# A change to a kernel

A Trainium2 kernel in Tile. Each change is traced through the code before it is run; then its result is given, and at the end why.

## The inputs

The reference program's inputs, by name, type and shape:

~~~text
x: float32 [4, 64, 64, 128]
L0_conv_cv1_w: float32 [64, 64]
L0_conv_cv1_g: float32 [64]
L0_conv_cv1_b: float32 [64]
L0_conv_in_proj_w: float32 [256, 64]
L0_conv_dw_w: float32 [3, 3, 1, 128]
L0_conv_dw_b: float32 [128]
L0_conv_x_proj_w: float32 [4, 36, 128]
L0_conv_dt_w: float32 [4, 128, 4]
L0_conv_dt_b: float32 [4, 128]
L0_conv_A_logs: float32 [512, 16]
L0_conv_Ds: float32 [512]
L0_conv_ln_g: float32 [128]
L0_conv_ln_b: float32 [128]
L0_conv_out_proj_w: float32 [64, 128]
L0_conv_cv2_w: float32 [64, 64]
L0_conv_cv2_g: float32 [64]
L0_conv_cv2_b: float32 [64]
L0_conv_bn0_g: float32 [64]
L0_conv_bn0_b: float32 [64]
L0_conv_c1_w: float32 [3, 3, 64, 64]
L0_conv_c1_b: float32 [64]
L0_conv_bn1_g: float32 [64]
L0_conv_bn1_b: float32 [64]
L0_conv_c2_w: float32 [3, 3, 64, 64]
L0_conv_c2_b: float32 [64]
L0_conv_bn2_g: float32 [64]
L0_conv_bn2_b: float32 [64]
L0_conv_c3_w: float32 [64, 64]
L0_conv_c3_b: float32 [64]
L0_conv_cv_w: float32 [64, 64]
L0_conv_cv_g: float32 [64]
L0_conv_cv_b: float32 [64]
L0_conv_cv3_w: float32 [128, 128]
L0_conv_cv3_g: float32 [128]
L0_conv_cv3_b: float32 [128]
L1_conv_ln1_w: float32 [128]
L1_conv_ln1_b: float32 [128]
L1_conv_in_proj_w: float32 [128, 512]
L1_conv_conv_w: float32 [256, 1, 3, 3]
L1_conv_conv_b: float32 [256]
L1_conv_x_proj_w: float32 [4, 40, 256]
L1_conv_dt_w: float32 [4, 256, 8]
L1_conv_dt_b: float32 [4, 256]
L1_conv_A_log: float32 [1024, 16]
L1_conv_Ds: float32 [1024]
L1_conv_onorm_w: float32 [256]
L1_conv_onorm_b: float32 [256]
L1_conv_out_proj_w: float32 [256, 128]
L1_conv_ln2_w: float32 [128]
L1_conv_ln2_b: float32 [128]
L1_conv_fc1_w: float32 [128, 512]
L1_conv_fc1_b: float32 [512]
L1_conv_fc2_w: float32 [512, 128]
L1_conv_fc2_b: float32 [128]
L2_conv_ln1_w: float32 [128]
L2_conv_ln1_b: float32 [128]
L2_conv_ln2_w: float32 [128]
L2_conv_ln2_b: float32 [128]
L2_conv_rel_pos: float32 [9, 8]
L2_conv_d_w1: float32 [392, 128]
L2_conv_d_b1: float32 [128]
L2_conv_d_w2: float32 [128, 1]
L2_conv_d_b2: float32 [1]
L2_conv_r_w1: float32 [392, 128]
L2_conv_r_b1: float32 [128]
L2_conv_r_w2: float32 [128, 1]
L2_conv_r_b2: float32 [1]
L2_conv_v_w: float32 [128, 128]
L2_conv_v_b: float32 [128]
L2_conv_o_w: float32 [128, 128]
L2_conv_o_b: float32 [128]
L2_conv_eml_gamma: float32 [1]
L2_conv_eml_lam: float32 [1]
L2_conv_eml_bias: float32 [1]
L3_conv_qkv_w: float32 [128, 384]
L3_conv_qkv_b: float32 [384]
L3_conv_proj_w: float32 [128, 128]
L3_conv_proj_b: float32 [128]
L3_conv_rpb: float32 [4, 13, 13]
L3_conv_g1_w: float32 [128, 64]
L3_conv_g1_b: float32 [64]
L3_conv_g2_w: float32 [64, 1]
L3_conv_g2_b: float32 [1]
~~~

## The kernel

This version passes the check below. Parts that the changes do not touch are left out, as marked.

~~~python
from contextlib import ExitStack
import numpy as np
import concourse.bass as bass
import concourse.tile as tile
from concourse import mybir
from concourse.masks import make_identity
F32 = mybir.dt.float32
BF16 = mybir.dt.bfloat16
AF = mybir.ActivationFunctionType
ALU = mybir.AluOpType
AX = mybir.AxisListType
PSUM = bass.MemoryType.PSUM
DRAM = bass.MemoryType.DRAM
P = 128
H = 64
HW = 64
L = HW * HW
T = 512
NCH = L // T
ROWS = T // HW
NS = 16
ND = 4
NG = 16
TS = 1024
HALVES = TS // T
NSTEP = L // TS
EPS = 1e-5
NEG = -1e30
RANKS = (4, 8)
TILES = (1, 2)
def image(t):
    return t.rearrange("p (r w) -> p r w", w=HW)
def chunk(c):
    return slice(c * T, (c + 1) * T)
class Consts:
    def __init__(self, tc, pool, d_gather, d_spread):
        nc = tc.nc
# ... lines 38 to 46 stand in the diff
        make_identity(nc, self.ident)
        self.ones128 = pool.tile([P, P], F32, name="ones128")
        nc.vector.memset(self.ones128, 1.0 / 128.0)
        self.cen128 = pool.tile([P, P], F32, name="cen128")
        nc.vector.tensor_sub(self.cen128, self.ident, self.ones128)
        self.cen256 = pool.tile([P, P], F32, name="cen256")
        self.neg256 = pool.tile([P, P], F32, name="neg256")
        nc.vector.memset(self.neg256, -1.0 / 256.0)
        nc.vector.tensor_add(self.cen256, self.ident, self.neg256)
        self.eps = pool.tile([P, 1], F32, name="eps")
        nc.vector.memset(self.eps, EPS)
class Counted:
    def __init__(self, engine, plan, kind):
        self.engine, self.plan, self.kind = engine, plan, kind
    def __getattr__(self, name):
        call = getattr(self.engine, name)
        kind = self.kind
        def counted(*args, **kw):
            out = kw.get("out", args[0] if args else None)
            if kind == "PE":
                lhs, rhs = args[1:3]
                us = (2.4e-3 if rhs.dtype == F32 else 1.0e-3) * columns(rhs) * columns(lhs) / P
            elif kind == "ACT":
# ... lines 70 to 77 left out
def columns(t):
    return int(np.prod(t.shape[1:]))
# ... lines 80 to 88 left out
        self.at = dict(PE=0.0, ACT=0.0, POOL=0.0)
# ... lines 90 to 99 left out
        self.at = dict(PE=0.0, ACT=0.0, POOL=0.0)
# ... lines 101 to 115 left out
        at = self.at
# ... lines 117 to 165 left out
class ScanWeights:
    def __init__(self, tc, C, pool, layer, d_xp, d_dtw, d_av):
        nc = tc.nc
        self.layer, self.nct, self.rank = layer, TILES[layer], RANKS[layer]
        nct, rank = self.nct, self.rank
        self.nc, self.pool, self.d_xp, self.d_dtw = nc, pool, d_xp, d_dtw
        n = ND * nct * NG
        av = pool.tile([P, n + 2 * ND * nct], F32, name=f"av{layer}")
        nc.sync.dma_start(out=av, in_=d_av)
        self.a = av[:, 0:n]
        nc.scalar.activation(self.a, self.a, AF.Exp)
        nc.vector.tensor_scalar_mul(self.a, self.a, -1.0)
        self.dtb = av[:, n : n + ND * nct].rearrange("p (k t) -> p k t", k=ND)
        ds = av[:, n + ND * nct :].rearrange("p (t k) -> p t k", t=nct)
        self.dsum = pool.tile([P, nct], F32, name=f"dsum{layer}")
        nc.vector.reduce_sum(self.dsum, ds, axis=AX.X)
        self.pick = pool.tile([P, P], F32, name=f"pick{layer}")
        one, two = (C.ident[:, i * H + rank + NS : i * H + rank + 2 * NS] for i in range(2))
        both = [P, NS, P // NS]
        nc.vector.tensor_add(
            self.pick.rearrange("p (n i) -> p n i", n=NS),
            one.unsqueeze(2).to_broadcast(both),
            two.unsqueeze(2).to_broadcast(both),
        )
    def load(self):
        nct, most = self.nct, max(TILES)
        tile = self.pool.tile([P, most * ND * (H + P)], F32, name="xpdt", tag="xpdt", bufs=1)
        self.xp = tile[:, 0 : nct * ND * H].rearrange("p (t k h) -> p t k h", t=nct, k=ND)
        at = most * ND * H
# ... lines 195 to 201 stand in the diff
        self.first = first
        self.x_done = False
        self.xc, self.xdd, self.prepared, self.states, self.y = [], {}, {}, {}, None
        self.steps = [
            (k, c) for k in range(ND) for c in (reversed(range(NSTEP)) if k >= 2 else range(NSTEP))
        ]
NU = ND * NSTEP * NG
AHEAD = 22
class Scans:
    def __init__(self, tc, C, pool, psum, dram, tasks, plan):
# ... lines 212 to 217 stand in the diff
    @staticmethod
    def view(t, k, c, part, parts):
        n = TS // parts
        at = c * TS + part * n
        if k % 2 == 0:
            return image(t[:, at : at + n])
        return t.rearrange("p (h w) -> p w h", w=HW)[:, at // HW : (at + n) // HW, :]
    def tile(self, name, bufs, tag=None, shape=(P, TS), dtype=F32):
        return self.pool.tile(list(shape), dtype, name=name, tag=tag or name, bufs=bufs)
    def bank(self):
        self.plan.holder = "prep"
        return self.psum.tile([P, T], F32, name="ms", tag="ms", bufs=1)
    def fetch(self, t):
        if t.first:
            t.xc = t.first.xc
            return
        self.plan.flush("side")
        t.xc = [self.pool.tile([P, L], F32, name=f"xc{i}", tag=f"xc{i}", bufs=1) for i in range(t.W.nct)]
        for c in range(NSTEP):
            for i, xc in enumerate(t.xc):
                cols = slice(c * TS, (c + 1) * TS)
                self.nc.sync.dma_start(out=xc[:, cols], in_=t.xcd[i][:, cols])
                yield
    def prepare(self, t, step):
        nc, W, half, post = self.plan, t.W, self.half, self.plan.post
        begin = self.plan.now
        k, c = t.steps[step]
        R = W.rank
# ... lines 246 to 252 stand in the diff
            )
            ps = self.bank()
            for ti in range(W.nct):
                for i in range(HALVES):
                    nc.tensor.matmul(
                        image(ps[i * H : (i + 1) * H, :]),
                        W.xp[:, ti, k, :],
                        self.view(t.xc[ti], k, c, i, HALVES),
                        start=ti == 0,
                        stop=ti == W.nct - 1,
                    )
                if ti + 1 < W.nct:
                    yield "PE ACT" if ti + 2 == W.nct else "PE"
            nc.scalar.copy(xd, ps)
            def store_xd():
                for i in range(HALVES):
                    nc.sync.dma_start(out=xdd[:, half(i)], in_=xd[i * H : i * H + rows, :])
            post("prep", store_xd)
            ready = max(self.plan.done, self.plan.now) + LANDING
            yield "PE ACT"
        else:
            xdd, ready = t.first.xdd[step], begin
            for i in range(HALVES):
                nc.sync.dma_start(out=xd[i * H : i * H + rows, :], in_=xdd[:, half(i)])
            yield "PE ACT", self.plan.now + LANDING
        out = t.prepared[step] = {"xd": xd}
        def repeat():
            out["B"] = self.tile("repB", 2)
            src = bass.AP(xdd.tensor, xdd.offset + R * TS, [[TS, NS], [0, 8], [1, TS]])
            nc.sync.dma_start(out=out["B"], in_=src)
        post("rep", repeat, max(begin + 5 * UNIT, ready))
        bias = W.dtb[:, k, t.ct : t.ct + 1]
        delta, low = self.tile("delta", 1), self.tile("low", 1)
        for i in range(HALVES):
# ... lines 287 to 294 stand in the diff
            nc.scalar.activation(low[:, half(i)], ps, AF.Abs, bias=bias)
            nc.scalar.activation(delta[:, half(i)], ps, AF.Relu, bias=bias)
            yield "PE ACT" if i + 1 < HALVES else "ACT"
        nc.scalar.activation(low, low, AF.Exp, scale=-1.0)
        yield "ACT"
        nc.scalar.activation(low, low, AF.Ln, bias=1.0)
        yield "POOL"
        nc.gpsimd.tensor_add(delta, delta, low)
        yield "ACT POOL"
        parts = self.tile("parts", 1, shape=(P, 3, TS), dtype=BF16)
        nc.scalar.copy(parts[:, 0, :], delta)
        nc.gpsimd.tensor_mul(image(low), image(delta), self.view(t.xc[t.ct], k, c, 0, 1))
        yield "POOL"
        t.x_done = step == len(t.steps) - 1
        dud = out["du"] = self.dram.tile([P, TS], F32, name="dud", tag="dud", bufs=3)
        post("prep", lambda: nc.sync.dma_start(out=dud, in_=low))
        nc.gpsimd.tensor_sub(delta, delta, parts[:, 0, :])
        yield "ACT"
        nc.scalar.copy(parts[:, 1, :], delta)
        yield "POOL"
# ... lines 315 to 321 stand in the diff
        for i in range(12):
            j, part = divmod(i, 3)
            post("rep", lambda part=part, j=j: own(part, j), begin + (9 + 0.7 * i) * UNIT)
        yield ""
    def unit(self, u):
        n, i = divmod(u, NU)
        step, g = divmod(i, NG)
        i, jj, j = g // 8, g % 8 // 2, g % 2
        j += 2 * i
        t = self.tasks[n]
        return t, step, jj, j, 4 * j + jj
    def load(self, u):
        t, step, jj, j, g = self.unit(u)
        if g == 0:
            self.plan.flush("prep")
        dud = t.prepared[step]["du"]
        dub = self.live["dub", u] = self.tile("dub", 5)
        src = bass.AP(dud.tensor, dud.offset + 8 * g * TS, [[0, NS], [TS, 8], [1, TS]])
        self.nc.sync.dma_start(out=dub, in_=src)
    def times_b(self, u):
        t, step, jj, j, g = self.unit(u)
        if u % 2 == 0:
            self.live["h", u // 2] = self.tile("h", 3, shape=(P, 2, TS))
        dbu = self.live["h", u // 2][:, u % 2, :]
        self.nc.gpsimd.tensor_mul(dbu, self.live.pop(("dub", u)), t.prepared[step]["B"])
    def decay(self, u):
        t, step, jj, j, g = self.unit(u)
        dp = t.prepared[step]["delta"]
        da = self.live["da", u] = self.psum.tile([P, TS], F32, name="da", tag="da", bufs=2)
        for i in range(HALVES):
            cols = self.half(i)
            self.nc.tensor.matmul(da[:, cols], self.C.spread[:, jj, :], dp[:, j, cols], start=True, stop=True)
        at = (t.steps[step][0] * t.W.nct + t.ct) * NG + g
        self.nc.scalar.activation(da, da, AF.Exp, scale=t.W.a[:, at : at + 1])
    def scan(self, u):
        nc = self.nc
        t, step, jj, j, g = self.unit(u)
        way = slice(None, None, -1) if t.steps[step][0] >= 2 else slice(None)
        da, pair = self.live.pop(("da", u)), self.live["h", u // 2]
        h = pair[:, u % 2, :]
        nc.vector.tensor_tensor_scan(
            h[:, way],
            da[:, way],
            h[:, way],
            0.0 if step % NSTEP == 0 else t.states[step - 1][:, u % NG : u % NG + 1],
            ALU.mult,
            ALU.add,
        )
        if u % 2:
            hc = self.live["hc", u // 2] = self.tile("hc", 2, shape=(P, 2, TS))
            nc.vector.tensor_mul(hc, pair, t.prepared[step]["C"].unsqueeze(1).to_broadcast([P, 2, TS]))
    def save(self, p):
        t, step, jj, j, g = self.unit(2 * p)
        pair = self.live.pop(("h", p))
        i = 2 * p % NG
        if i == 0:
            t.states[step] = self.tile("state", 2, shape=(P, NG))
        if step % NSTEP < NSTEP - 1:
            end = 0 if t.steps[step][0] >= 2 else TS - 1
            self.nc.scalar.copy(t.states[step][:, i : i + 2], pair[:, :, end])
# ... lines 382 to 390 stand in the diff
    @staticmethod
    def part(t, k, c, b):
        y = t[:, b * L // 2 : (b + 1) * L // 2]
        if k % 2 == 0:
            return y[:, c * T : (c + 1) * T]
        n = TS // HW
        return y.rearrange("p (r w) -> p w r", w=HW)[:, c * n : (c + 1) * n, :]
    @staticmethod
    def like_part(ps, k):
        return ps if k % 2 == 0 else ps.rearrange("p (w r) -> p w r", r=HW // 2)
    def sum_so_far(self, u):
        t, step, jj, j, g = self.unit(u)
        k, c = t.steps[step]
        b = u % NG // 8
        yps = self.live["yps"] = self.psum.tile([P, T], F32, name="yps", tag="yps", bufs=1)
        if k == 0:
            if step == 0 and b == 0:
                t.skip = self.tile("skip", 1, shape=(P, P))
                self.nc.vector.tensor_scalar_mul(t.skip, self.C.ident, t.W.dsum[:, t.ct : t.ct + 1])
            for i in range(HALVES):
                self.nc.tensor.matmul(
                    image(yps[i * H : (i + 1) * H, :]),
                    t.skip[:, b * H : (b + 1) * H],
                    self.view(t.xc[t.ct], k, c, i, HALVES),
# ... lines 415 to 417 left out
        else:
            self.nc.tensor.matmul(
                self.like_part(yps, k), self.C.ident, self.part(t.y, k, c, b), start=True, stop=False
            )
    def add_up(self, p):
        hc = self.live.pop(("hc", p))
        for v in range(2):
            t, step, jj, j, g = self.unit(2 * p + v)
            for i in range(HALVES):
                at = i * H + 32 * v
# ... lines 428 to 430 left out
                else:
                    rhs = hc[:, v, :].rearrange("p (r i l) -> p r i l", i=HALVES, l=ROWS)[:, :, i, :]
                    out = out.rearrange("p (r l) -> p r l", l=ROWS)
                self.nc.tensor.matmul(out, self.C.gather[jj], rhs, start=False, stop=jj == 3)
    def keep(self, u):
        nc = self.nc
        t, step, jj, j, g = self.unit(u)
# ... lines 438 to 441 left out
        nc.scalar.copy(self.part(t.y, k, c, b), self.like_part(self.live.pop("yps"), k))
        if step < len(t.steps) - 1:
            return
        for i in range(HALVES):
            for v in range(2):
                at, to = i * H + 32 * v, b * H + 32 * v
# ... lines 448 to 450 left out
    def run(self, between):
        total = NU * len(self.tasks)
        first = self.tasks[0]
        first.W.load()
        for _ in self.fetch(first):
            pass
        for _ in self.prepare(first, 0):
# ... lines 458 to 460 left out
        for u in range(-7, total):
# ... lines 462 to 486 left out
            if rest == 0 and 0 < ahead < total // NG:
                n, step = divmod(ahead, NU // NG)
                if step == 0 and self.tasks[n].W is not self.tasks[n - 1].W:
                    self.tasks[n].W.load()
                if step == 0 and fetched < n:
                    fetch, fetched = self.fetch(self.tasks[n]), n
                    for _ in range(self.tasks[n].W.nct):
                        next(fetch, None)
                pieces = Lane(self.plan, "prep", self.prepare(self.tasks[n], step))
            n, step = divmod(ahead + 1, NU // NG)
            if step == 0 and fetched < n < len(self.tasks) and self.tasks[n - 1].x_done:
                fetch, fetched = self.fetch(self.tasks[n]), n
            next(fetch, None)
            while (pieces.count < rest - 4 or pieces.fits()) and pieces.step():
                pass
            if u >= 0:
                n, i = divmod(u, NU)
                if self.later:
                    self.later.pop(0)()
                between(n, i)
            if 0 <= u + 6 < total:
                self.load(u + 6)
        self.add_up(total // 2 - 1)
        self.save(total // 2 - 1)
        self.keep(total - 1)
        while self.later:
            self.later.pop(0)()
class Side:
    def __init__(self, tc, C, pool, psum, dram, x_in, d0, d1, plan):
        self.tc, self.nc, self.C = tc, plan, C
# ... lines 517 to 522 stand in the diff
            nc.vector.tensor_add(self.fold, self.fold, C.ident[:, 32 * i : 32 * i + 32])
        self.x0 = x_in
        nb = x_in.shape[0]
        self.x1 = dram.tile([nb, P, L], F32, name="x1")
        self.x2 = dram.tile([nb, P, L], F32, name="x2")
        self.d0a, self.d0b, d_v0 = d0
        self.v0 = self.tile("v0", tag="v0", shape=(P, d_v0.shape[1]))
        nc.sync.dma_start(out=self.v0, in_=d_v0)
        d_wa, d_wb, d_v1 = d1
        self.v1 = self.tile("v1", tag="v1", shape=(P, d_v1.shape[1]))
        nc.sync.dma_start(out=self.v1, in_=d_v1)
        v = self.v0
        self.cv12g, self.cv12b, self.bn0g, self.bn0b = (v[:, i : i + 1] for i in range(4))
        self.c3b, self.cvg, self.cvb, self.cv3g, self.cv3b, self.lng, self.lnb = (v[:, i : i + 1] for i in range(10, 17))
        self.dwb0, self.dww0 = v[:, 17:21], v[:, 21:33]
        self.cb = self.tile("cb", shape=(P, 2))
        self.bn12g = [v[:, i : i + 1] for i in (5, 8)]
        for i in range(2):
            bias, g, b = (v[:, 4 + 3 * i + j : 5 + 3 * i + j] for j in range(3))
            nc.vector.scalar_tensor_tensor(self.cb[:, i : i + 1], bias, g, b, ALU.mult, ALU.add)
        v = self.v1
        ln1w, ln1b, ln2w, ln2b, self.fc2b = (v[:, i : i + 1] for i in range(5))
        fc1b = v[:, 5:9]
# ... lines 546 to 548 left out
        self.bias1 = self.tile("bias1", tag="bias1", shape=(P, 8))
        self.w1a = dram.tile([P, 512], F32, name="w1a")
        self.w1b = dram.tile([P, 1280], F32, name="w1b")
        ps = self.bank()
# ... lines 553 to 558 left out
        ps = self.bank()
# ... lines 560 to 568 left out
        for b in range(nb):
            for layer in range(2):
                for ct in range(TILES[layer]):
                    key = layer, b, ct
                    self.xcd[key] = dram.tile([P, L], F32, name=f"xcd{layer}{b}{ct}")
                    self.yd[key] = dram.tile([P, L], F32, name=f"yd{layer}{b}{ct}")
                    self.xid[key] = dram.tile([P, L], F32, name=f"xid{layer}{b}{ct}")
                    self.szd[key] = dram.tile([P, L], F32, name=f"szd{layer}{b}{ct}")
            self.catd[b] = dram.tile([H, L], F32, name=f"catd{b}")
            self.ld[b] = [dram.tile([H, L], F32, name=f"ld{b}{i}") for i in range(2)]
    def tile(self, name, tag=None, shape=(P, T), bufs=1):
        tag = tag or name
        if tag == "o":
            self.turn += 1
            tag = self.output()
        if tag in self.storing:
            self.flush()
        return self.pool.tile(list(shape), F32, name=name, tag=tag, bufs=bufs)
# ... lines 587 to 602 left out
    def weights(self, src):
        self.flush()
        wt = self.tile("wts", shape=(P, 1280))[:, 0 : src.shape[1]]
        self.nc.sync.dma_start(out=wt, in_=src)
        return wt
    def act(self, out, in_, func, **kw):
        self.nc.scalar.activation(out, in_, func, **kw)
        if self.nc.running:
            self.nc.scalar.preload_act_table_set("natural_log_exp_and_others")
    def fetch(self, name, src):
        t = self.tile(name, bufs=2)
        self.nc.sync.dma_start(out=t, in_=src)
        self.landed = self.nc.now + LANDING
        return t
    @staticmethod
    def across(d, row, rows, c):
        return bass.AP(d.tensor, d.offset + row * L + c * T, [[T, P // rows], [L, rows], [1, T]])
    def tap(self, ps, lhs, pad, row, dx, **kw):
        out, at = slice(max(1 - dx, 0), min(HW + 1 - dx, HW)), slice(max(dx - 1, 0), min(HW - 1 + dx, HW))
        self.nc.tensor.matmul(image(ps)[:, :, out], lhs, pad[:, row : row + ROWS, at], **kw)
    def rows(self, pad, part, src, first, count):
        nc = self.nc
        a, b = max(first, 0), min(first + count, HW)
        if a > first:
            nc.gpsimd.memset(pad[part, 0 : a - first, :], 0.0)
        if b < first + count:
            nc.gpsimd.memset(pad[part, b - first : count, :], 0.0)
        nc.sync.dma_start(out=pad[part, a - first : b - first, :], in_=image(src)[:, a:b, :])
# ... lines 631 to 637 stand in the diff
        return tiles, start
    def depthwise(self, w, bias, src, dst):
# ... lines 640 to 650 stand in the diff
            for dy in range(3):
                self.rows(pad, slice(dy * n, (dy + 1) * n), src[i * n : (i + 1) * n], half * HW // 2 + dy - 1, HW // 2)
        tiles, start = self.halves(load)
        for m in range(8):
            i, half = divmod(m, 2)
            pad, landed = tiles.pop()
            yield "PE", landed
            ps = self.bank()
# ... lines 659 to 665 stand in the diff
                    start(m + 1)
                yield "PE" if dx != 2 else self.when("TAB", "o")
            o = self.tile("o")
            self.act(o, ps, AF.Silu, bias=bias[:, i : i + 1])
            self.store("o", self.across(dst, i * n, n, 4 * half), o)
    def conv(self, w, src):
        lo, hi = slice(0, H), slice(H, P)
        yield "SP"
        self.flush()
        def load(pad, half):
            self.rows(pad, hi, src, half * HW // 2 - 1, HW // 2 + 2)
            self.rows(pad, lo, src, half * HW // 2, HW // 2)
        tiles, start = self.halves(load)
        for c in range(0, NCH, 2):
            if c % 4 == 0:
                pad, landed = tiles.pop()
                if c == 0:
                    start(1)
# ... lines 684 to 693 stand in the diff
        C, ps = self.C, self.bank()
        if len(xs) == 1:
            self.nc.tensor.matmul(ps, C.cen128, xs[0], start=True, stop=True)
        else:
            for n, x in enumerate(xs):
                self.nc.tensor.matmul(ps, C.cen256 if n == i else C.neg256, x, start=n == 0, stop=n == 1)
        return ps
    def norm(self, xs, out, then):
        nc, C = self.nc, self.C
        ds, sqs = [], []
        for i in range(len(xs)):
            ps = self.centered(xs, i)
            yield "ACT"
            d = self.tile(f"d{i}")
            nc.scalar.copy(d, ps)
            ds.append(d)
            if len(xs) == 1:
                sq = self.tile("sq")
                nc.scalar.activation(sq, ps, AF.Square)
                sqs.append(sq)
            yield "ACT" if i + 1 == len(xs) > 1 else "PE"
        if len(xs) > 1:
            for x, d in zip(xs, ds):
# ... lines 717 to 719 left out
        ps = self.bank()
# ... lines 721 to 726 left out
        nc.scalar.activation(rs, ps, AF.Ln, bias=C.eps, scale=1.0 / len(xs))
# ... lines 728 to 733 left out
    def pre0(self, b):
        self.before = True
        nc = self.nc
        wt = self.weights(self.d0a[:, 0 : 3 * P])
        cv12, inp = wt[:, 0:P], wt[0:H, P : 3 * P]
        lo, hi = slice(0, H), slice(H, P)
        x = self.fetch("x", self.x0[b, :, chunk(0)])
        for c in range(NCH):
# ... lines 742 to 751 left out
            nc.gpsimd.tensor_scalar(l[hi], rl[hi], self.bn0g[hi], self.bn0b[hi], ALU.mult, ALU.add)
# ... lines 753 to 758 left out
            self.store("sq", self.ld[b][0][:, chunk(c)], l[hi])
# ... lines 760 to 767 left out
    def convs(self, b):
        self.before = True
# ... lines 770 to 772 left out
        c3, cw = wt[:, 0:H], wt[:, H:].rearrange("p (n t c) -> p n t c", n=2, t=6)
        lo, hi = slice(0, H), slice(H, P)
        for i in range(2):
            for item in self.conv(cw[:, i], self.ld[b][i]):
# ... lines 777 to 783 left out
                if i == 0:
                    self.store(tag, self.across(self.ld[b][1], 0, H, c), l)
# ... lines 786 to 789 left out
                for half in (lo, hi):
# ... lines 791 to 794 left out
                self.store("o", self.across(self.catd[b], 0, H, c), o)
                yield "PE"
    def post0(self, b):
        self.before = False
        nc = self.nc
        lo, hi = slice(0, H), slice(H, P)
        wt = self.weights(self.d0b)
        cv, outp, cv3 = wt[lo, 0:H], wt[:, H : 2 * H], wt[:, P : 2 * P]
        y = self.fetch("x", self.yd[0, b, 0][:, chunk(0)])
        yield "PE", self.nc.now + FOUR_LANDING
        for c in range(NCH):
# ... lines 806 to 826 left out
            nc.tensor.matmul(ps[hi, :], cv, r[lo], start=True, stop=True)
            yield "TAB"
            self.act(cat[hi], ps[hi, :], AF.Silu, scale=self.cvg[hi], bias=self.cvb[hi])
# ... lines 830 to 839 left out
    def pre1(self, b):
        self.before = True
# ... lines 842 to 870 left out
        for ct in range(2):
            yield from self.depthwise(self.dww1[:, ct, :], self.dwb1[:, ct, :], self.xid[1, b, ct], self.xcd[1, b, ct])
    def post1(self, b, chunks=range(NCH), wt=None):
        self.before = False
# ... lines 875 to 878 left out
        def start(c):
            big = self.tile("big", shape=(P, 4, T))
            for ct in range(2):
                nc.sync.dma_start(out=big[:, ct, :], in_=self.yd[1, b, ct][:, chunk(c)])
            for ct in range(2):
                nc.sync.dma_start(out=big[:, 2 + ct, :], in_=self.szd[1, b, ct][:, chunk(c)])
            self.landed = nc.now + FOUR_LANDING
            return [big[:, i, :] for i in range(2)], [big[:, i, :] for i in range(2, 4)]
        ys, szs = start(chunks[0])
        yield "PE", self.landed
        for c in chunks:
# ... lines 890 to 892 left out
            for ct, n in enumerate(ns):
                nc.scalar.activation(n, n, AF.Identity, scale=self.onw[:, ct : ct + 1], bias=self.onb[:, ct : ct + 1])
                yield "POOL"
                nc.gpsimd.tensor_mul(n, n, szs[ct])
                yield "ACT" if ct == 0 else "PE"
            ps = self.bank()
            for ct, n in enumerate(ns):
                nc.tensor.matmul(ps, outp[:, ct, :], n, start=ct == 0, stop=ct == 1)
# ... lines 901 to 909 left out
            hid = self.tile("hid", "big", (P, 4, T))
# ... lines 911 to 930 left out
class Aside(Side):
    def __init__(self, side, n, spans, bank):
        self.__dict__.update(side.__dict__)
        self.storing, self.free = set(), {}
        parts = [span[:, i * T : (i + 1) * T] for span in spans for i in range(NCH)]
        big, parts = n * NCH // 2, parts[NCH:]
        self.big = spans[0][:, big * T : (big + 4) * T].rearrange("p (i t) -> p i t", i=4)
        self.parts, self.turn, self.own_bank = dict(), 0, bank
        names = ("d0", "d1", "sq", "x2", "o", "x", "x'")
        for i, name in enumerate(names):
            self.parts[name] = parts[n * len(names) + i]
    def tile(self, name, tag=None, shape=(P, T), bufs=1):
        tag = tag or name
        if tag == "big":
            return self.big
        if bufs == 2:
            self.turn += 1
            tag += "'" * (self.turn % 2)
        return self.parts[tag]
# ... lines 950 to 959 left out
    at = {which: n for n, which in enumerate(scans)}
    side = [(name, b, at.get(after, -1), at.get(before, len(scans))) for name, b, after, before in side]
    return scans, side
def scan_layers(tc, C, nb, x_in, d0, s0, d1, s1, out):
    nc = tc.nc
    with ExitStack() as es:
# ... lines 966 to 975 left out
        for n, (layer, b) in enumerate(groups):
            first = None
            for ct in range(TILES[layer]):
                xcd = [side.xcd[layer, b, i] for i in range(TILES[layer])]
                t = Task(Ws[layer], b, ct, first, xcd, side.yd[layer, b, ct])
# ... lines 981 to 1008 left out
        with tc.manual_schedule():
            for _ in side.pre0(0):
# ... lines 1011 to 1017 left out
            lanes = [side] + [
                Aside(side, n, spans, bank)
                for n, bank in enumerate(
                    lambda name=name, bufs=bufs: psum.tile([P, TS], F32, name=name, tag=name, bufs=bufs)[:, 0:T]
# ... lines 1022 to 1028 left out
PW = HW + 2
HR = HW // 2 + 2
class Edges:
    def __init__(self, tc, C, es, nb, x_in, x_out, d_w, d_rel, d_v):
        self.nc, self.C, self.x_in, self.x_out = tc.nc, C, x_in, x_out
        nc = self.nc
        wp = es.enter_context(tc.tile_pool(name="l2w", bufs=1))
# ... lines 1036 to 1038 left out
        w = wp.tile([P, d_w.shape[1]], F32, name="w")
# ... lines 1040 to 1044 left out
        v = wp.tile([P, d_v.shape[1]], F32, name="v")
# ... lines 1046 to 1069 left out
        ps = self.bank()
# ... lines 1071 to 1080 left out
        ps = self.bank()
# ... lines 1082 to 1084 left out
        fold = wp.tile([P, 32], F32, name="fold")
        nc.vector.tensor_copy(fold, C.ident[:, 0:32])
        for j in range(1, 4):
            nc.vector.tensor_add(fold, fold, C.ident[:, 32 * j : 32 * j + 32])
        row = wp.tile([P, 1], F32, name="row")
        nc.vector.reduce_sum(row, fold[:, 0:NB], axis=AX.X)
        self.mass = wp.tile([P, P], F32, name="mass")
        nc.vector.memset(self.mass, 0.0)
        for j in range(4):
            part = slice(32 * j, 32 * j + 32)
            nc.vector.tensor_copy(self.mass[part, part], row[part].to_broadcast([32, 32]))
# ... lines 1096 to 1108 left out
        for t in self.vals:
            nc.vector.tensor_copy(t.rearrange("p h w -> p (h w)"), vb.to_broadcast([P, HR * PW]))
# ... lines 1111 to 1114 left out
    def tile(self, name, bufs=1, shape=(P, T)):
        return self.pool.tile(list(shape), F32, name=name, tag=name, bufs=bufs)
    def statistics(self, b, c):
        nc, C, at = self.nc, self.C, {}
# ... lines 1119 to 1133 left out
        ps = self.bank()
        self.nc.tensor.matmul(ps, self.C.ones128, sq, start=True, stop=True)
        self.nc.scalar.copy(out, ps)
    def project(self, b, c):
# ... lines 1138 to 1142 left out
        def part(i):
            ps = self.bank()
            nc.tensor.matmul(ps, self.wnei[:, i, :], n, start=True, stop=True)
            self.rows(self.near[i][s], 1 + r * ROWS, image(ps), i)
            if c == 4:
                self.rows(self.near[i][0], HR - 1, image(ps)[:, 0:1, :], i)
        return [scale] + [lambda i=i: part(i) for i in range(2)]
    def rows(self, pad, first, some, i):
        to = pad[:, first : first + some.shape[1], 1 : 1 + HW]
        self.nc.scalar.activation(to, some, AF.Identity, bias=self.inb[:, i : i + 1])
    def values(self, b, s):
        def part(c, rows, first):
            ps = self.bank()
            n = self.norm[b % 2][:, c, rows.start * HW : rows.stop * HW]
            ps = ps[:, 0 : n.shape[1]]
            self.nc.tensor.matmul(ps, self.vw, n, start=True, stop=True)
            self.rows(self.vals[s], first, image(ps), 2)
        pieces = [lambda r=r: part(4 * s + r, slice(0, ROWS), 1 + r * ROWS) for r in range(4)]
        edge = (4, slice(0, 1), HR - 1) if s == 0 else (3, slice(ROWS - 1, ROWS), 0)
        return pieces + [lambda: part(*edge)]
# ... lines 1163 to 1165 left out
    def edges(self, b, s, side):
# ... lines 1167 to 1180 left out
        for n in range(steps):
# ... lines 1182 to 1190 left out
            dy, dx = divmod(t, 3)
            hids = []
            for pair in range(2):
                hid = self.tile("hid", 6, (P, 2, T))
                row = 2 * ROWS * pair + dy
                nc.vector.tensor_add(
                    hid.rearrange("p i (r w) -> p (i r) w", w=HW),
                    cen[pair].rearrange("p i (r w) -> p (i r) w", w=HW),
                    self.near[m][s][:, row : row + 2 * ROWS, dx : dx + HW],
# ... lines 1200 to 1255 left out
    def roots(self, logs):
        for rows in logs:
            self.nc.scalar.activation(rows, rows, AF.Ln, bias=self.C.eps)
        for rows in logs:
            self.nc.scalar.activation(rows, rows, AF.Exp, scale=-0.5)
    def gather(self, b, s, half, alone=False):
# ... lines 1262 to 1264 left out
        spread = {}
        def load(t):
            gd = half["gd"]
            spread[t] = self.tile("spread", 2, (P, 4, T))
            src = bass.AP(gd.tensor, gd.offset + t * T, [[0, P], [32 * T, 4], [1, T]])
            nc.sync.dma_start(out=spread[t], in_=src)
        def gate(t, pair):
            if pair == 0 and t + 1 < NB:
                load(t + 1)
            dy, dx = divmod(t, 3)
            js = slice(2 * pair, 2 * pair + 2)
            acc = half["acc"][:, js, :]
            part = acc if t == 0 else self.tile("part", 2, (P, 2, T))
            row = 2 * pair * ROWS + dy
            nc.vector.tensor_mul(
                part.rearrange("p i (r w) -> p (i r) w", w=HW),
                spread[t][:, js, :].rearrange("p i (r w) -> p (i r) w", w=HW),
                self.vals[s][:, row : row + 2 * ROWS, dx : dx + HW],
            )
            if t:
                (nc.vector if alone and pair else nc.gpsimd).tensor_add(acc, acc, part)
# ... lines 1286 to 1317 left out
def staggered(chunks):
    pieces = [chunk[0] for chunk in chunks[:1]]
    for i, (_, center, square, _) in enumerate(chunks):
# ... lines 1321 to 1328 left out
def merged(a, b):
    mixed = sorted([(i / len(a), 0, i) for i in range(len(a))] + [(i / len(b), 1, i) for i in range(len(b))])
    return [(a, b)[which][i] for _, which, i in mixed]
def layer2(tc, C, nb, x_in, x_out, d_w, d_rel, d_v, beside):
    with ExitStack() as es:
# ... lines 1334 to 1341 left out
        with tc.manual_schedule():
# ... lines 1343 to 1347 left out
            for b in range(nb):
                for s in range(2):
# ... lines 1350 to 1366 left out
                    if halves:
                        ahead = merged(E.gather(*halves[-1]), ahead)
# ... lines 1369 to 1373 left out
            run(E.gather(*last, alone=True))
# ... lines 1375 to 1382 left out
def first_key_row(t):
    return min(max(2 * t - 3, 0), HW - NKR)
def window_masks():
    m = np.full((P, len(CASES), NKR * HW), NEG, np.float32)
    for i, t in enumerate(CASES):
        for q in range(P):
            r, c = 2 * t + q // HW, q % HW
            r0 = min(max(r - KS // 2, 0), HW - KS) - first_key_row(t)
            c0 = min(max(c - KS // 2, 0), HW - KS)
            m[q, i].reshape(NKR, HW)[r0 : r0 + KS, c0 : c0 + KS] = 0.0
    return m
class Attention:
    NH, HD, LEAD = 4, 32, 2
    def __init__(self, tc, C, es, nb, x_in, y_out, d_w, d_v, d_b, lines, d_mask):
# ... lines 1397 to 1399 left out
        wp = es.enter_context(tc.tile_pool(name="l3w", bufs=1))
# ... lines 1401 to 1404 left out
        w = wp.tile([P, d_w.shape[1]], F32, name="w")
# ... lines 1406 to 1408 left out
        v = wp.tile([P, d_v.shape[1]], F32, name="v")
# ... lines 1410 to 1421 left out
        nc.vector.tensor_copy(vbs, vb.to_broadcast([P, P]))
        ps = self.bank()
# ... lines 1424 to 1426 left out
        self.bias = [wp.tile([P, self.NH, NKR * HW], F32, name=f"bias{i}") for i in range(len(CASES))]
    def bring_bias(self, i):
        nc, t = self.nc, CASES[i]
        mask = self.work.tile([P, NKR * HW], F32, name="mask", tag="mask", bufs=1)
        nc.sync.dma_start(out=mask, in_=self.d_mask[:, i, :])
        for h in range(self.NH):
            for r in range(2):
                dist = first_key_row(t) - (2 * t + r) + KS
                src = bass.AP(
                    self.lines.tensor,
                    self.lines.offset + (h * ND2 + dist) * HW * P + HW - 1,
                    [[P - 1, HW], [HW * P, NKR], [1, HW]],
                )
                nc.sync.dma_start(
                    out=self.bias[i][r * HW : (r + 1) * HW, h, :].rearrange("p (k w) -> p k w", w=HW),
# ... lines 1442 to 1457 left out
    def project(self, b, c):
# ... lines 1459 to 1484 left out
        def values(name, rows):
            ps = self.bank()
            for i, row in enumerate(rows):
                if row >= 0:
                    nc.tensor.matmul(
                        ps[:, i * P : (i + 1) * P], x[:, row * HW : row * HW + P], self.vw, start=True, stop=True
                    )
            v = im[name] = self.one.tile([P, 4, P], F32, name=name, tag=name)
            at = slice(sum(row < 0 for row in rows), 4)
# ... lines 1494 to 1505 left out
    def scores(self, n):
# ... lines 1507 to 1510 left out
        for h in range(self.NH):
            ch = slice(h * self.HD, (h + 1) * self.HD)
            self.nc.tensor.matmul(
                sps[:, h, :], q[ch], im["k"][ch, base * HW : (base + NKR) * HW], start=True, stop=True
# ... lines 1515 to 1547 left out
    def weigh(self, n):
# ... lines 1549 to 1551 left out
        for j in range(4):
            name, i = self.values(t, j)
            for h in range(self.NH):
                ch = slice(h * self.HD, (h + 1) * self.HD)
                self.nc.tensor.matmul(d[ch, 3, :], im[name][:, i, ch], st[:, h, j, :], start=j == 0, stop=j == 3)
    def one_over(self, n):
# ... lines 1558 to 1560 left out
        nc.gpsimd.tensor_copy(wide, total.unsqueeze(2).to_broadcast([P, self.NH, self.HD]))
# ... lines 1562 to 1583 left out
    def run(self):
# ... lines 1585 to 1598 left out
        for n in range(total + 4):
# ... lines 1600 to 1628 left out
            for _ in range(-(-len(pieces) // left)):
                pieces.pop(0)()
ND2 = 2 * KS + 1
def bias_lines(nc, pool, dram, d_rpb):
# ... lines 1633 to 1635 left out
        nc.sync.dma_start(out=line[h * ND2 + 1 : h * ND2 + 14, 57:70], in_=d_rpb[h])
    lines = dram.tile([4 * ND2, HW, P], F32, name="lines")
    def spread():
        nc.sync.dma_start(out=lines, in_=line.unsqueeze(1).to_broadcast([4 * ND2, HW, P]))
    return lines, spread
def layer3(tc, C, nb, x_in, y_out, *d):
    with ExitStack() as es:
        with tc.manual_schedule():
            Attention(tc, C, es, nb, x_in, y_out, *d).run()
def cols(*arrays):
    out = []
    for a in arrays:
        a = np.asarray(a)
        a = a.reshape(a.shape[0], -1)
        if a.shape[0] < P:
            a = np.concatenate([a, np.zeros((P - a.shape[0], a.shape[1]), a.dtype)])
        out.append(a)
    return np.ascontiguousarray(np.concatenate(out, 1))
def halves(a):
    a = np.asarray(a)
    return np.swapaxes(a.reshape(-1, P, *a.shape[1:]), 0, 1)
def scan_arrays(x_proj, dt_w, dt_b, a_log, d):
    nk, rows, di = x_proj.shape
# ... lines 1659 to 1665 stand in the diff
    gather = np.zeros((P, 4, 32), np.float32)
# ... lines 1667 to 1673 stand in the diff
    return np.tile(a.reshape(4, 32).T, (4, 1))
def folded_taps(a):
    return np.transpose(a.reshape(4, 32, 3, 3), (2, 1, 0, 3)).reshape(96, 12)
def pack1(p):
    return (
        cols(p["in_proj_w"]),
        cols(halves(p["out_proj_w"]), p["fc1_w"], halves(p["fc2_w"])),
        cols(
            p["ln1_w"], p["ln1_b"], p["ln2_w"], p["ln2_b"], p["fc2_b"],
            halves(p["fc1_b"]),
            halves(p["onorm_w"]), halves(p["onorm_b"]),
            *(folded_bias(a) for a in p["conv_b"].reshape(2, P)),
            *(folded_taps(a) for a in p["conv_w"].reshape(2, P, 9)),
        ),
    )
def pack0(p):
    def low(a):
        return np.concatenate([np.zeros_like(a), a])
    def shuffled(a):
        return np.swapaxes(a.reshape(2, 64, *a.shape[1:]), 0, 1).reshape(a.shape)
    cv12 = np.zeros((P, P), np.float32)
    cv12[H:, :H] = p["cv1_w"].T
    cv12[:H, H:] = p["cv2_w"].T
    def paired(a):
        w = np.transpose(a.reshape(3, 3, H, H), (0, 2, 1, 3))
        return np.concatenate([both(w[1], w[0]), low(w[2])], 1)
    def both(one, two):
        return np.concatenate([one, two])
# ... lines 1702 to 1714 left out
def pack2(p):
    def everywhere(a):
        return np.broadcast_to(a.reshape(1, 1), (P, 1))
    return dict(
# ... lines 1719 to 1721 left out
        rel=np.ascontiguousarray(
            np.concatenate([p["d_w1"][384:], p["r_w1"][384:], p["rel_pos"].T], 1)
# ... lines 1724 to 1730 left out
def pack3(p):
    return dict(
        w=cols(p["qkv_w"], p["proj_w"], p["g1_w"]),
        v=cols(
            p["qkv_b"][0:P], p["qkv_b"][P : 2 * P], np.broadcast_to(p["g2_b"].reshape(1, 1), (P, 1)),
            p["qkv_b"][2 * P :], p["g1_b"], p["g2_w"],
        ),
        b=np.ascontiguousarray(np.broadcast_to(p["proj_b"], (P, P))),
        rpb=p["rpb"],
        mask=window_masks(),
    )
def layers(tc, nb, x_in, y_out, units, d0, s0, d1, s1, d2, d3):
    with ExitStack() as es:
        const = es.enter_context(tc.tile_pool(name="const", bufs=1))
        dram = es.enter_context(tc.tile_pool(name="between", bufs=1, space=DRAM))
        C = Consts(tc, const, *units)
        d_w3, d_v3, d_b3, d_rpb, d_mask = d3
        lines, spread_lines = bias_lines(tc.nc, const, dram, d_rpb)
        x2 = dram.tile([nb, P, L], F32, name="x2")
        scan_layers(tc, C, nb, x_in, d0, s0, d1, s1, x2)
        x3 = dram.tile([nb, P, L], F32, name="x3")
        layer2(tc, C, nb, x2, x3, *d2, spread_lines)
        layer3(tc, C, nb, x3, y_out, d_w3, d_v3, d_b3, lines, d_mask)
def kernel(**inputs):
    import concourse.bacc as bacc
    from concourse.bass_utils import run_bass_kernel_spmd
# ... lines 1757 to 1763 stand in the diff
        arrays[name] = np.ascontiguousarray(a)
        return nc.dram_tensor(name, a.shape, mybir.dt.from_np(a.dtype), kind="ExternalInput").ap()
    def own(i):
        prefix = f"L{i}_conv_"
        return {n[len(prefix) :]: a for n, a in inputs.items() if n.startswith(prefix)}
    x_in = load("x", np.transpose(x.reshape(nb, L, P), (0, 2, 1)))
    p0, p1 = own(0), own(1)
    weights = [
        selectors(),
        pack0(p0),
        scan_arrays(p0["x_proj_w"], p0["dt_w"], p0["dt_b"], p0["A_logs"], p0["Ds"]),
        pack1(p1),
        scan_arrays(p1["x_proj_w"], p1["dt_w"], p1["dt_b"], p1["A_log"], p1["Ds"]),
        tuple(pack2(own(2)).values()),
        tuple(pack3(own(3)).values()),
    ]
    weights = [[load(f"w{i}_{j}", a) for j, a in enumerate(group)] for i, group in enumerate(weights)]
    y_out = nc.dram_tensor("out_dram", (nb, L, P), F32, kind="ExternalOutput").ap()
    with tile.TileContext(nc) as tc:
        layers(tc, nb, x_in, y_out, *weights)
    r = run_bass_kernel_spmd(nc, [arrays], core_ids=[0])
    return r.results[0]["out_dram"].reshape(x.shape)
~~~

## The check

Each version is built for the chip and then run in the instruction-level simulator with its race detector on. The run must end, and the outputs must be finite and agree with the reference within bounds. A version can fail by a data race, a semaphore race, a deadlock, NaN or inf, wrong values, a read of memory that it has not written, or a refusal by the build. The simulator fills memory that was never written with NaN and refuses most reads of bytes that still belong to an earlier tile. Tile gives a tile its slot at its first write; tiles of one tag take their slots in the order in which the code first writes them, while other ready work may be reordered; a deadlock over slots is found when the kernel is built. The race detector takes semaphore waits and drains, with what follows from them, as order. Queue order serves between TensorE's matmuls and transposes, except in the row-tile case below; on another engine it does not order a compute instruction's write after an earlier compute instruction's read, whatever the distance. It also counts as data races, when nothing orders them, two engines on one PSUM bank and 32-partition quadrant, reads included; two matmuls from different row tiles of one tiling mode into one bank and quadrant; and two Pool instructions in which different Q7 cores both read or both write the same 16 partitions, the cores being counted from each operand's start partition. A wait on an engine's compute instruction covers its earlier compute instructions. Most reads of SBUF or PSUM bytes last written under another tensor's name are refused, padding included.

## Change 1, to the kernel above

~~~diff
--- before.py
+++ after.py
@@ -38,9 +38,9 @@
         gather = pool.tile([P, 56], F32, name="gather")
         nc.sync.dma_start(out=gather, in_=d_gather)
         self.gather = [gather[:, 24 - 8 * jj : 56 - 8 * jj] for jj in range(4)]
-        self.spread = pool.tile([96, 4, P], BF16, name="spread")
+        self.spread = pool.tile([P, 4, P], BF16, name="spread")
         with tc.tile_pool(name="spread32", bufs=1) as tmp:
-            spread = tmp.tile([96, 4, P], F32, name="spread32")
+            spread = tmp.tile([P, 4, P], F32, name="spread32")
             nc.sync.dma_start(out=spread, in_=d_spread)
             nc.vector.tensor_copy(self.spread, spread)
         self.ident = pool.tile([P, P], F32, name="ident")
@@ -195,7 +195,7 @@
         self.dtw = tile[:, at : at + ND * nct * P].rearrange("p (k c) -> p k c", k=ND)
         self.nc.sync.dma_start(out=self.xp, in_=self.d_xp)
         for i in range(HALVES):
-            self.nc.sync.dma_start(out=self.dtw[i * H : i * H + self.rank], in_=self.d_dtw)
+            self.nc.sync.dma_start(out=self.dtw[i * H : (i + 1) * H], in_=self.d_dtw)
 class Task:
     def __init__(self, W, b, ct, first, xcd, yd):
         self.W, self.b, self.ct, self.xcd, self.yd = W, b, ct, xcd, yd
@@ -212,6 +212,11 @@
         self.tc, self.nc, self.C, self.plan = tc, tc.nc, C, plan
         self.pool, self.psum, self.dram, self.tasks = pool, psum, dram, tasks
         self.live, self.later = {}, []
+        self.dps = [self.tile(f"dp{i}", 1, shape=(P, 4, TS), dtype=BF16) for i in range(2)]
+        self.xds = [self.tile(f"xd{i}", 1, shape=(P, T)) for i in range(2)]
+        for dp, xd in zip(self.dps, self.xds):
+            self.nc.vector.memset(dp[96:P], 0.0)
+            self.nc.vector.memset(xd, 0.0)
     @staticmethod
     def half(i):
         return slice(i * T, (i + 1) * T)
@@ -246,7 +251,7 @@
         rows = R + 2 * NS
         if t.first is None:
             yield "PE" if W.nct > 1 else "PE ACT"
-        xd = self.tile("xd", 2, shape=(P, T))
+        xd = self.xds[step % 2]
         if t.first is None:
             xdd = t.xdd[step] = self.dram.tile(
                 [rows, TS], F32, name="xdd", tag=f"xdd{W.layer}", bufs=(4, 2 * len(t.steps))[W.layer]
@@ -287,8 +292,8 @@
             ps = self.bank()
             nc.tensor.matmul(
                 ps,
-                W.dtw[i * H : i * H + R, k, t.ct * P : (t.ct + 1) * P],
-                xd[i * H : i * H + R, :],
+                W.dtw[i * H : (i + 1) * H, k, t.ct * P : (t.ct + 1) * P],
+                xd[i * H : (i + 1) * H, :],
                 start=True,
                 stop=True,
             )
@@ -315,7 +320,7 @@
         nc.gpsimd.tensor_sub(parts[:, 2, :], delta, parts[:, 1, :])
         def own(part, j):
             if j == part == 0:
-                out["delta"] = self.tile("dp", 2, shape=(96, 4, TS), dtype=BF16)
+                out["delta"] = self.dps[step % 2]
             nc.sync.dma_start(
                 out=out["delta"][32 * part : 32 * part + 32, j, :], in_=parts[32 * j : 32 * j + 32, part, :]
             )
@@ -382,9 +387,8 @@
     def bring_c(self, u):
         t, step, jj, j, g = self.unit(u)
         c = t.prepared[step]["C"] = self.psum.tile([P, TS], F32, name="C", tag="C", bufs=1)
-        rows = t.W.rank + 2 * NS
         for i in range(HALVES):
-            at = slice(i * H, i * H + rows)
+            at = slice(i * H, (i + 1) * H)
             self.nc.tensor.matmul(
                 c[:, self.half(i)], t.W.pick[at, :], t.prepared[step]["xd"][at, :], start=True, stop=True
             )
@@ -517,6 +521,9 @@
         self.storing, self.free, self.turn, self.before = set(), {}, 0, True
         self.pool, self.psum, self.dram = pool, psum, dram
         nc = self.nc
+        self.pads = [self.tile(f"pad{i}", shape=(P, HW // 2 + 2, HW)) for i in range(2)]
+        for pad in self.pads:
+            nc.vector.memset(pad, 0.0)
         self.fold = self.tile("fold", shape=(P, 32))
         nc.vector.tensor_copy(self.fold, C.ident[:, 0:32])
         for i in range(1, 4):
@@ -631,7 +638,7 @@
     def halves(self, load):
         tiles = []
         def start(n):
-            pad = self.tile("pad", shape=(P, HW // 2 + 2, HW), bufs=2)
+            pad = self.pads[n % 2]
             load(pad, n)
             tiles.append((pad, self.nc.now + ROWS_LANDING))
         start(0)
@@ -640,11 +647,11 @@
         nc, n = self.nc, 32
         yield "SP POOL"
         self.flush()
-        diag = self.tile("diag", "big", (3 * n, 12, n))
+        diag = self.tile("diag", "big", (P, 12, n))
         nc.gpsimd.tensor_mul(
             diag,
-            self.fold[0 : 3 * n].unsqueeze(1).to_broadcast([3 * n, 12, n]),
-            w[0 : 3 * n].unsqueeze(2).to_broadcast([3 * n, 12, n]),
+            self.fold.unsqueeze(1).to_broadcast([P, 12, n]),
+            w.unsqueeze(2).to_broadcast([P, 12, n]),
         )
         def load(pad, m):
             i, half = divmod(m, 2)
@@ -659,7 +666,7 @@
             for dx in (1, 0, 2):
                 for j in range(4):
                     self.tap(
-                        ps[j * n : (j + 1) * n, :], diag[:, 3 * i + dx, :], pad[0 : 3 * n], j * ROWS,
+                        ps[j * n : (j + 1) * n, :], diag[:, 3 * i + dx, :], pad, j * ROWS,
                         dx, start=dx == 1, stop=dx == 2,
                     )
                 if dx == 1 and m + 1 < 8:
@@ -684,10 +691,9 @@
             yield "PE", landed
             ps = self.bank()
             for t, (dy, dx) in enumerate(((0, 1), (0, 0), (0, 2), (2, 0), (2, 1), (2, 2))):
-                part = hi if dy else slice(0, P)
                 for j, half in enumerate((lo, hi)):
                     row = (c % 4 + j) * ROWS + dy
-                    self.tap(ps[half, :], w[part, dx + 3 * (dy > 0), :], pad[part], row, dx, start=t == 0, stop=t == 5)
+                    self.tap(ps[half, :], w[:, dx + 3 * (dy > 0), :], pad, row, dx, start=t == 0, stop=t == 5)
                 yield "PE" if t < 5 else self.when("ACT", f"d{c // 2 % 2}")
             yield c, ps
     def centered(self, xs, i):
@@ -1659,7 +1665,7 @@
     a = np.transpose(a_log.reshape(nk, di // 8, 8, NS), (3, 2, 0, 1)).reshape(P, nk * di // 8)
     return (
         np.ascontiguousarray(halves(np.transpose(np.pad(x_proj, ((0, 0), (0, H - rows), (0, 0))), (2, 0, 1)))),
-        np.ascontiguousarray(np.transpose(dt_w, (2, 0, 1))),
+        np.ascontiguousarray(np.pad(np.transpose(dt_w, (2, 0, 1)), ((0, H - dt_w.shape[2]), (0, 0), (0, 0)))),
         cols(a, np.swapaxes(halves(dt_b.T), 1, 2), halves(d.reshape(nk, di).T)),
     )
 def selectors():
@@ -1667,7 +1673,8 @@
     for p in range(P):
         for jj in range(4):
             gather[p, jj, 8 * jj + p % 8] = 1.0
-    spread = np.tile(np.transpose(gather, (2, 1, 0)), (3, 1, 1))
+    spread = np.tile(np.transpose(gather, (2, 1, 0)), (4, 1, 1))
+    spread[96:] = 0.0
     gather = np.concatenate([gather[:, 3, :], np.zeros((P, 24), np.float32)], 1)
     return gather, np.ascontiguousarray(spread)
 def folded_bias(a):
@@ -1757,7 +1764,7 @@
     inputs = {name: np.asarray(a) for name, a in inputs.items()}
     x = inputs["x"]
     nb = x.shape[0]
-    nc = bacc.Bacc("TRN2", target_bir_lowering=False, num_devices=1)
+    nc = bacc.Bacc("TRN2", target_bir_lowering=False, num_devices=1, dynamic_dma_scratch_size=1024)
     arrays = {}
     def load(name, a):
         name = f"in_{name}_dram"
~~~

### Trace

1. Hunks, in order.
- `Consts`: `spread` and `spread32` grow from 96 to 128 partitions.
- `load`: the `dtw` DMA fills 64 rows per half instead of `rank`.
- `Scans.__init__`: new fixed tiles `dp0/1` [128,4,1024] bf16 and `xd0/1` [128,512]; VectorE memsets of `dp[96:P]` and all of `xd`.
- `prepare`: `xd` becomes `xds[step % 2]`; the delta matmul into bank `ms` contracts over 64 rows; `out["delta"]` becomes `dps[step % 2]`.
- `bring_c`: contracts over 64 rows into PSUM tag `C`.
- `Side.__init__`, `halves`: fixed, zeroed `pad0/1` [128,34,64] replace tag `pad`.
- `depthwise`: `diag` and the taps use 128 partitions.
- `conv`: every tap uses 128 partitions.
- `scan_arrays`, `selectors`: `dt_w` zero-padded to 64 rows; `spread` tiled four times, rows 96 and up zeroed.
- `kernel`: `dynamic_dma_scratch_size=1024`.

2. `decay`. The host array is [32,4,128] tiled to [128,4,128], equal to the tile. The matmul reads `spread[:, jj, :]` and `dp[:, j, cols]` on 128 partitions. Who writes `dp`? `own(part, j)` writes partitions 32·part to 32·part+32 for part 0..2 and j 0..3; `memset(dp[96:P], 0.0)` writes the last quadrant under the same name. The added rows give 0 × 0.

3. `dtw`. The source is `transpose(dt_w, (2,0,1))`, [rank, 4, di], padded to [64, 4, di]. The destination `dtw[i*H:(i+1)*H]` is [64, 4, nct·128]. Each `load()` makes a new `xpdt` tile, and the two DMAs cover partitions 0–63 and 64–127 of the columns that the matmul reads, so nothing of the earlier tile is read. Rows `rank`..63 are zero.

4. Can `xd` hold NaN in the added rows, where 0 × NaN would spread? With `t.first is None`, `nc.scalar.copy(xd, ps)` writes all 128 rows. `ps[i*H:(i+1)*H]` is fully written by matmuls whose `xp` is padded to H columns, so rows 36..63 (layer 0) or 40..63 (layer 1) of each half are zero. In the `else` branch the DMAs write 40 rows per half; rows 40..63 keep the memset or the zeros of an earlier copy, under the same tile name. Rows R..R+31 hold B and C values, finite, and meet zero `dtw` rows. The sum is unchanged.

5. `bring_c`. `pick` is the sum of identity columns `rank+NS+n` and `H+rank+NS+n`, n < 16, written on all 128 partitions. It is non-zero only on rows rank+16..rank+31 of each half, so the rows added to `at` contribute nothing.

6. Reuse of the fixed `xd` and `dp`. A fixed tile has no slot release: a write traced before the last read of the old contents would silently replace them. A task has 16 steps, an even count, so the parity alternates across tasks as well (step 15 uses index 1, the next step 0 index 0). The lines that compute `ahead` and `rest` and call `decay` and `bring_c` are left out. The printed constants, `AHEAD = 22`, `NG = 16`, `range(-7, total)` and `0 < ahead`, put the start of `prepare` for global step s+1 at u = 16s − 6.
- Step 1 starts at u = −6 in index 1; step 0 was prepared before the loop in index 0.
- Step 2 starts at u = 10 and overwrites `xds[0]`. Its old readers are the delta matmuls and `store_xd` of step 0, and `bring_c`. `load` flushes `"prep"` at g = 0, and `scan` at u = 1 already needs `prepared[0]["C"]`. All precede u = 10.
- `dps[0]` is read by `decay` up to unit 15. Step 2's `own` calls are posted for `begin + (9 + 0.7·i)·UNIT`, about units 19 to 27, after unit 15 and before the first read at unit 32.
- A middle step and the last shift by multiples of 16 with the same margins, the smallest about three units.
The writers are SP DMAs and ScalarE, the readers TensorE and DMA; Tile records these accesses on one tile and places the semaphores.

7. `depthwise`. `fold` is built on all 128 partitions. `dww0 = v[:, 21:33]` and the layer 1 taps come from `folded_taps`, 96 rows, and `cols` appends zeros to a short array, as `pack1` shows; the matching lines of `pack0` are left out. So `diag[96:128]` is zero. `diag` needs 1536 bytes per partition as before, inside tag `big`. `pad[96:128]`, rows 0..31, holds the memset or image rows left by `conv`, finite and under the same name. For m = 0, `pads[0]` is read while `start(1)` fills `pads[1]`; at m = 3, `start(4)` refills `pads[0]`, last read at m = 2; m = 7 reads `pads[1]`, and the next call begins with `pads[0]`, last read at m = 6.

8. `conv`. The `hi` load writes 34 rows, the `lo` load 32. At c % 4 = 2, j = 1, dy = 2, row = 3·8 + 2 = 26 and the tap reads rows 26..33, now on `lo` too. Rows 32 and 33 of partitions 0–63 are written by no load, `depthwise` stopping at row 31. `nc.vector.memset(pad, 0.0)` writes them, and they stay zero. The weights there are `low(w[2])`, zeros on the lower half. `start(0)` and `start(1)` take different tiles, the last readers of both being traced earlier.

9. Row tiles and banks. The delta matmuls of i = 0 and i = 1 come from row tiles 0 and 64 into the single `ms` bank, but the second waits for the slot, released after the `Abs` and `Relu` activations, which waited for the first. In `bring_c` the halves of [128,1024] fp32 are separate 2 KiB banks, and the next `C` follows the VectorE reads. The taps of `conv` and `depthwise` now all use the whole 128 rows, one row tile, where queue order serves.

10. Pool cores. The memsets in `rows` start at partition 0 (`pad[0:32]`) or 64 (`pad[64:96]`, `pad[hi]`); those that share partitions share the start, hence the cores. The `diag` multiply has all operands at partition 0, and the new memsets run on VectorE, each on its own tile.

11. Space and scratch. `dp` (2 × 8 KiB), `xd` (2 × 2 KiB) and `pad` (2 × 8704 bytes) take per partition what the two-slot tags took. The Trainium skill, "SBUF — State Buffer", states that the scratch is the descriptor ring carve-out of DMAs issued from GpSimd; every printed `dma_start` is on `nc.sync`. On a smallest size that the build accepts, the Trainium skill does not say.

12. Weighing. No printed line leads to a fault. The riskiest new access is the `conv` tap on rows 32–33 of the lower partitions, closed by `nc.vector.memset(pad, 0.0)` together with `low(w[2])`. Next comes the refill of `dps`, closed by the `9 + 0.7 * i` delay. Remaining doubt lies in the scratch size and the unprinted loop lines. The version is expected to pass.

Verdict before the run: it passes the check (chance of passing: 76 in 100).

### Result

The version passed the check.

## Why change 1 passed

A near version read memory that it had not written, or went out of bounds:

~~~text
RuntimeError: Attempt to read data for sbuf tensor pad_383 (id: 75) accessed memory that's potentially conflicting with
  - pad_120 (line 591, 
~~~

From that version to this one:

~~~diff
--- before.py
+++ after.py
@@ -213,6 +213,9 @@
         self.pool, self.psum, self.dram, self.tasks = pool, psum, dram, tasks
         self.live, self.later = {}, []
-        for _ in range(2):
-            self.nc.vector.memset(self.parts()[96:P], 0.0)
+        self.dps = [self.tile(f"dp{i}", 1, shape=(P, 4, TS), dtype=BF16) for i in range(2)]
+        self.xds = [self.tile(f"xd{i}", 1, shape=(P, T)) for i in range(2)]
+        for dp, xd in zip(self.dps, self.xds):
+            self.nc.vector.memset(dp[96:P], 0.0)
+            self.nc.vector.memset(xd, 0.0)
     @staticmethod
     def half(i):
@@ -227,6 +230,4 @@
     def tile(self, name, bufs, tag=None, shape=(P, TS), dtype=F32):
         return self.pool.tile(list(shape), dtype, name=name, tag=tag or name, bufs=bufs)
-    def parts(self):
-        return self.tile("dp", 2, shape=(P, 4, TS), dtype=BF16)
     def bank(self):
         self.plan.holder = "prep"
@@ -251,5 +252,5 @@
         if t.first is None:
             yield "PE" if W.nct > 1 else "PE ACT"
-        xd = self.tile("xd", 2, shape=(P, T))
+        xd = self.xds[step % 2]
         if t.first is None:
             xdd = t.xdd[step] = self.dram.tile(
@@ -320,5 +321,5 @@
         def own(part, j):
             if j == part == 0:
-                out["delta"] = self.parts()
+                out["delta"] = self.dps[step % 2]
             nc.sync.dma_start(
                 out=out["delta"][32 * part : 32 * part + 32, j, :], in_=parts[32 * j : 32 * j + 32, part, :]
@@ -521,6 +522,7 @@
         self.pool, self.psum, self.dram = pool, psum, dram
         nc = self.nc
-        for _ in range(2):
-            nc.vector.memset(self.pad(), 0.0)
+        self.pads = [self.tile(f"pad{i}", shape=(P, HW // 2 + 2, HW)) for i in range(2)]
+        for pad in self.pads:
+            nc.vector.memset(pad, 0.0)
         self.fold = self.tile("fold", shape=(P, 32))
         nc.vector.tensor_copy(self.fold, C.ident[:, 0:32])
@@ -634,10 +636,8 @@
             nc.gpsimd.memset(pad[part, b - first : count, :], 0.0)
         nc.sync.dma_start(out=pad[part, a - first : b - first, :], in_=image(src)[:, a:b, :])
-    def pad(self):
-        return self.tile("pad", shape=(P, HW // 2 + 2, HW), bufs=2)
     def halves(self, load):
         tiles = []
         def start(n):
-            pad = self.pad()
+            pad = self.pads[n % 2]
             load(pad, n)
             tiles.append((pad, self.nc.now + ROWS_LANDING))
~~~

The change widens matmul operands to partitions and rows that no load fills: `pad[96:128]` in `depthwise`, rows 32 and 33 of the lower half of `pad` in `conv`, `dp[96:P]` in `decay`, and, in the `else` branch of `prepare`, rows 40 to 63 of each half of `xd`. Zero weights make those values harmless where they are finite, but the check's stated rule refuses a read of bytes last written under another tensor's name. The version holds because `self.pads` are two fixed tiles, zeroed once by `nc.vector.memset(pad, 0.0)` and reused through `self.pads[n % 2]`, so the zeros and the later loads carry one name.

The near version zeroed two tiles of tag `pad` and then took a new tile from `self.pad()` at each `start`. The new tile got the slot but not ownership of the zeros. The message shows the clash of two tiles of the tag: a read of `pad_383` met memory of `pad_120`, likely one of the zeroed tiles. The reader is likely a `tap`; the message does not say whether in `depthwise` or `conv`. The kernel before the change was protected by `pad[0 : 3 * n]` and `pad[part]`, which read only bytes that `rows` had written.

`self.parts()` had the same shape of fault on `dp[96:P]` (not run); `self.dps` closes it. The near version's `xd` had another (not run): it took a new tile of tag `xd` at each step with no memset, the DMAs of the `else` branch fill 40 rows per half, and the matmuls read 64; the zeroed `self.xds` close that. On the chip the near version's stale bytes would likely be finite and meet zero weights (not run).

The trace in hindsight. Steps 7 and 8 decided it: they named the unloaded bytes of `pad` (partitions 96 to 127; rows 32 and 33, from row 3·8 + 2 = 26 through 33) and the memset under the same name. Steps 2 and 4 did the same for `dp` and `xd`. Step 6 inferred the start u = 16s − 6 and the three-unit margin from constants, the lines for `ahead`, `rest` and `UNIT` being left out; step 7 rested on unprinted `pack0` lines. The pass settles, in the simulator, the refill order of `dps` and `xds`, and shows that the build accepts `dynamic_dma_scratch_size=1024`.

To carry over. When a change widens a matmul operand onto padding rows that meet zero weights, check that the padding is written under the very tile that is read. A memset of earlier tiles of a rotating tag does not count for tiles taken later from that tag.
